# A change to a kernel

A Trainium2 kernel in raw Bass. Each change is traced through the code before it is run; then its result is given, and at the end why.

## The inputs

From the reference program:

~~~python
kernel_name = 'mk_prb_d2_jaxref_r8_19a2d9'
~~~

The reference program's inputs, by name, type and shape:

~~~text
L0_attn_x: float32 [8, 512, 128]
L0_attn_w_in: float32 [384, 128]
L0_attn_b_in: float32 [384]
L0_attn_w_out: float32 [128, 128]
L0_attn_b_out: float32 [128]
L0_ffn_weight_q: int8 [128, 128]
L0_ffn_weight_scale: float32 [128]
L0_ffn_bias: float32 [128]
L1_attn_Wk: float32 [128, 128]
L1_attn_bk: float32 [128]
L1_attn_Wq: float32 [128, 128]
L1_attn_bq: float32 [128]
L1_attn_Wv: float32 [128, 128]
L1_attn_bv: float32 [128]
L1_ffn_norm_scale: float32 [128]
L1_ffn_w_router: float32 [8, 128]
L1_ffn_w_up: float32 [8, 512, 128]
L1_ffn_w_down: float32 [8, 128, 256]
~~~

## The kernel

This version passes the check below. Parts that the changes do not touch are left out, as marked.

~~~python
from contextlib import ExitStack
import concourse.bass as bass
from concourse import mybir
F32 = mybir.dt.float32
BF16 = mybir.dt.bfloat16
I32 = mybir.dt.int32
U32 = mybir.dt.uint32
ALU = mybir.AluOpType
ACT = mybir.ActivationFunctionType
AX = mybir.AxisListType
P = 128
NB = 8
T = 512
NT = T // P
H = 16
HD = P // H
HG = 4
# ... lines 18 to 36 left out
def ahead(u, first):
    if first and u < UNITS // 2:
        return [(1 + u // 2, v) for v in ((4, 5), (6, 7), (0, 1), (2, 3))[u]]
# ... lines 40 to 46 stand in the diff
        return ctx.enter_context(nc.sbuf_tensor(name, shape, dt))
    def sem(name):
        return ctx.enter_context(nc.semaphore(name))
# ... lines 50 to 52 left out
    wq = sb("wq", [P, P], BF16)
    b_col = sb("b_col", [P, 2])
    bq_col = sb("bq_col", [P, 1])
    bv_row = sb("bv_row", [P, P])
    ws_row = sb("ws_row", [P, P])
# ... lines 58 to 64 stand in the diff
    mhalf = sb("mhalf", [P, NT])
    xb = sb("xb", [P, NT, P])
    stats = sb("stats", [P, NT, 6])
# ... lines 68 to 83 left out
    xnT = [sb(f"xnT{i}", [P, T]) for i in range(2)]
# ... lines 85 to 97 left out
    ctxT = sb("ctxT", [P, T])
    x1s = sb("x1s", [P, NT, P])
    A = [ctx.enter_context(nc.psum_tensor(f"A{i}", [P, 512], F32)) for i in range(2)]
    SB = [ctx.enter_context(nc.psum_tensor(f"SB{i}", [P, 2, 512], F32)) for i in range(2)]
    PV = ctx.enter_context(nc.psum_tensor("PV", [P, 512], F32))
# ... lines 103 to 115 stand in the diff
     dve_rec, dve_ctx, dve_x1,
     act_bq, act_xnT, act_xqT, act_qf, act_q1, act_q2, act_kf, act_k1, act_k2, act_exp, act_pv, act_mT, act_ctxT,
     pe_xnT, pe_q, pe_k, pe_xqT, pe_ffn, pe_v, pe_A, pe_B, pe_PV, pe_mT, pe_ctx, pe_ctxT, pe_out) = (
# ... lines 119 to 130 left out
    def _(sp):
        def wait(sem, value):
            sp.wait_ge(sem, value)
            if not isinstance(value, int):
                sp.sem_inc(sp_passed)
        xv = x.rearrange("b (i p) d -> b p i d", p=P)
        x1v = x1_dram.rearrange("b (i p) d -> b p i d", p=P)
        def load_x(g):
            sp.dma_start(xb[:], xv[g]).then_inc(dma_x, 16)
# ... lines 140 to 143 left out
        def load_q(g, pg):
            wait(dma_pq, 16 * (g + 1))
            for par in range(2):
                for n, count, part in QRUNS:
                    r0 = 64 * par + HD * n
                    src = parts_dram[g, 0, part].rearrange("(b d a) t -> b d (a t)", b=2, d=HD)[par]
                    sp.dma_start(Qs[pg][r0:r0 + count * HD, :, :].rearrange("r a t -> r (a t)"),
                                 src.unsqueeze(0).to_broadcast([count, HD, H // 2 * T])).then_inc(dma_stack, 16)
                r0 = 64 * par + MROW
                sp.dma_start(Qs[pg][r0:r0 + 2, :, :], Qs[pg][r0 + 2:r0 + 4, :, :]).then_inc(dma_stack, 16)
        def load_k(g, pg):
            wait(dma_pk, 16 * (g + 1))
            for par in range(2):
                for n, count in KRUNS:
                    r0 = 64 * par + HD * n
                    src = parts_dram[g, 1].rearrange("s (b d a) t -> b s d (a t)", b=2, d=HD)[par, 0:count]
                    heads = Ks[pg][r0:r0 + count * HD, par * H // 2:(par + 1) * H // 2, :]
                    sp.dma_start(heads.rearrange("r a t -> r (a t)"), src).then_inc(dma_stack, 16)
# ... lines 162 to 169 left out
        sp.dma_start(xb[:], xv[0]).then_inc(dma_x, 16)
        sp.dma_start(w_in[:], w_inT).then_inc(dma_w, 16)
        sp.dma_start(w_out[:], w_outT).then_inc(dma_w, 16)
        sp.dma_start(wq8[:], wqT).then_inc(dma_w, 16)
        sp.dma_start(b_col[:], b_in[0:2 * P].rearrange("(c p) -> p c", p=P),
                     allow_slow_non_contiguous=True).then_inc(dma_w, 16)
        for row, src in ((bv_row, b_in[2 * P:3 * P]), (ws_row, wscale), (bo_row, b_out), (fb_row, fbias)):
            sp.dma_start(row[:], src.partition_broadcast(P)).then_inc(dma_w, 16)
# ... lines 178 to 195 left out
        def body(b, p, first, last):
# ... lines 197 to 211 left out
            if not first:
                wait(dve_x1, b)
                sp.dma_start(x1v[b - 1], x1s[:]).then_inc(dma_x1, 16)
            place_max(STEPS * b + 3, 3, p)
            if not last:
                store_parts(b + 2, 0)
                place_max(STEPS * b + 4, 0, o)
                store_parts(b + 2, 1)
# ... lines 220 to 225 stand in the diff
        sp.dma_start(x1v[NB - 1], x1s[:]).then_inc(dma_x1, 16)
# ... lines 227 to 232 stand in the diff
            pool.wait_ge(sem, value)
            if not isinstance(value, int):
                pool.sem_inc(pool_passed)
        pool.memset(ident[:], 0.0).then_inc(pool_const, 1)
        pool.memset(ident16[:], 0.0).then_inc(pool_const, 1)
        pool.memset(mask_lo[:], 0.0).then_inc(pool_const, 1)
        pool.memset(mask_hi[:], 0.0).then_inc(pool_const, 1)
        pool.memset(mhalf[:], -0.5).then_inc(pool_const, 1)
        wait(pool_const, 5)
        for m in (ident, ident16):
            pool.affine_select(out=m[:], in_=m[:], compare_op=ALU.not_equal, fill=1.0, base=0,
                               pattern=[[-1, P]], channel_multiplier=1).then_inc(pool_const, 1)
        pool.affine_select(out=mask_lo[:], in_=mask_lo[:], compare_op=ALU.is_ge, fill=NEG, base=0,
                           pattern=[[1, P]], channel_multiplier=-1).then_inc(pool_const, 1)
        pool.affine_select(out=mask_hi[:], in_=mask_hi[:], compare_op=ALU.is_ge, fill=NEG, base=0,
                           pattern=[[-1, P]], channel_multiplier=1).then_inc(pool_const, 1)
# ... lines 249 to 253 left out
        def rstd_of(g):
            wait(dve_ag, NT * (g + 1))
            pool.tensor_scalar(veps[:], mv[:, :, 1], 1e-5, None, ALU.add).then_inc(pool_ve, 1)
            wait(pool_ve, g + 1)
            pool.tensor_tensor(rstd[:], veps[:], mhalf[:], ALU.pow).then_inc(pool_rs, 1)
        def base_x(g):
# ... lines 260 to 262 left out
            pool.tensor_tensor(base0[:], xb[:], xn[:], ALU.add).then_inc(pool_b0, 1)
# ... lines 264 to 280 left out
        def base_ffn(g):
# ... lines 282 to 285 left out
            pool.tensor_tensor(base2[:], base1[:], ffn[:], ALU.add).then_inc(pool_b2, 1)
# ... lines 287 to 292 left out
        def third(g, which):
            tile, r, done, second, last = ((qp, rq, pool_q3, act_q2, dma_pq), (kp, rk, pool_k3, act_k2, dma_pk))[which]
            wait(second, g + 1)
            if not (isinstance(g, int) and g == 0):
                wait(last, 16 * g)
            pool.tensor_tensor(tile[:, 2, :], r[:], tile[:, 1, :], ALU.subtract).then_inc(done, 1)
        def masks(b, hg, kt):
            wait(act_exp, SLOTS * b + UNITS * hg + 2 * kt + 2)
            if kt > 0:
                blk = Pb[:, kt, :, 0:P]
                pool.affine_select(out=blk, in_=blk, compare_op=ALU.is_ge, fill=0.0, base=0,
                                   pattern=[[0, HG], [1, P]], channel_multiplier=-1).then_inc(pool_mask, 1)
            if kt < NT - 1:
                w = window(kt)[1]
                blk = Pb[:, kt, :, w - P:w]
                pool.affine_select(out=blk, in_=blk, compare_op=ALU.is_ge, fill=0.0, base=0,
                                   pattern=[[0, HG], [-1, P]], channel_multiplier=1).then_inc(pool_mask, 1)
# ... lines 310 to 320 left out
        wait(dve_const, 2)
# ... lines 322 to 335 left out
        def body(b, p, first, last):
            g = b + 2
            for u in range(SLOTS):
# ... lines 339 to 358 left out
                    if u == 30:
                        base_ffn(g)
# ... lines 361 to 366 stand in the diff
        SC = float(HD) ** -0.5
        act.activation(bq_col[:], b_col[:, 0:1], ACT.Copy, scale=SC).then_inc(act_bq, 1)
        def evac_xnT(g, pg):
            act.wait_ge(pe_xnT, g + 1)
            act.activation(xnT[pg][:], misc[:], ACT.Copy).then_inc(act_xnT, 1)
# ... lines 372 to 399 left out
        def exp(b, u):
# ... lines 401 to 453 left out
    def _(dve):
        def bn(g, tiles):
            dve.wait_ge(dma_x, 16 * (g + 1))
            for i in tiles:
                nc.vector.bn_stats(stats[:, i, :], xb[:, i, :]).then_inc(dve_bn, 1)
# ... lines 459 to 464 left out
        def norm(g, tiles):
# ... lines 466 to 470 left out
            for i in tiles:
                nc.vector.tensor_scalar(xn[:, i, :], xb[:, i, :], mv[:, i, 0:1], rstd[:, i:i + 1],
                                        ALU.subtract, ALU.mult).then_inc(dve_xn, 1)
# ... lines 474 to 476 left out
        def scales(g):
# ... lines 478 to 480 left out
            nc.vector.tensor_scalar(xscale[:], amax[:], 1e-6, 1.0 / 127.0, ALU.max, ALU.mult).then_inc(dve_xs, 1)
            dve.wait_ge(dve_xs, g + 1)
            nc.vector.reciprocal(xrec[:], xscale[:]).then_inc(dve_xr, 1)
        def ffn_out(g, tiles):
# ... lines 485 to 488 left out
            for i in tiles:
                nc.vector.scalar_tensor_tensor(ffn[:, i, :], misc[:, i * P:(i + 1) * P], xscale[:, i:i + 1],
                                               ws_row[:], ALU.mult, ALU.mult).then_inc(dve_ffn, 1)
        def evac_v(g, pg):
            dve.wait_ge(pe_v, g + 1)
            if isinstance(g, int) and g == 0:
                dve.wait_ge(dve_const, 6)
            elif not (isinstance(g, int) and g == 1):
                dve.wait_ge(pe_PV, STEPS * NT * (g - 1))
            nc.vector.tensor_tensor(Va[pg][:, :, :, 0:HD], misc[:].rearrange("p (i h d) -> p i h d", i=NT, d=HD),
                                    bv_row[:].rearrange("p (h d) -> p h d", d=HD).unsqueeze(1)
                                    .to_broadcast([P, NT, H, HD]), ALU.add).then_inc(dve_v, 1)
# ... lines 501 to 506 left out
        def max_parts(step, par):
# ... lines 508 to 510 left out
            src = mneg[:, par, :].rearrange("p (q a b) -> p q b a", a=2, b=2)
            dst = mp[:, par, :, :].rearrange("p q (b s a) -> p q b s a", b=2, s=2)
            nc.vector.tensor_copy(dst[:, :, :, 0, :], src).then_inc(dve_mp, 1)
            dve.wait_ge(dve_mp, 2 * step + 1)
            nc.vector.tensor_tensor(dst[:, :, :, 1, :], src, dst[:, :, :, 0, :], ALU.subtract).then_inc(dve_mp, 1)
# ... lines 516 to 599 left out
    def _(pe):
# ... lines 601 to 694 left out
        pe.wait_ge(pool_const, 9)
        pe.wait_ge(dma_w, 16 * NCONST)
        pe.wait_ge(dve_const, 1)
# ... lines 698 to 701 left out
        pe.wait_ge(dve_const, 1)
# ... lines 703 to 772 left out
NE = 8
HID = 256
TOPK = 2
TOKENS = NB * T
# ... lines 777 to 797 stand in the diff
    dest_i = sb("dest_i", [P, NT * TOPK], I32)
    dest = sb("dest", [P, NT * TOPK])
    part_i = sb("part_i", [P, 1], I32)
    part_f = sb("part_f", [P, 1])
    tile_i = sb("tile_i", [1, NTILES], I32)
    tile_f = sb("tile_f", [1, NTILES])
    nine_i = sb("nine_i", [1, NE + 1], I32)
# ... lines 805 to 811 stand in the diff
    rstd = sb("l1_rstd", [P, NT])
    xn = [sb(f"l1_xn{i}", [P, NT, P]) for i in range(2)]
# ... lines 814 to 816 left out
    rr = [sb(f"l1_rr{i}", [P, NT]) for i in range(2)]
    base = [sb(f"l1_base{i}", [P, NT, P]) for i in range(2)]
    xnT = sb("l1_xnT", [P, T])
    qT = [sb(f"l1_qT{i}", [P, T]) for i in range(2)]
    kT = [sb(f"l1_kT{i}", [P, T]) for i in range(2)]
# ... lines 822 to 833 left out
    em = sb("em", [P, NT])
# ... lines 835 to 837 left out
    M = [sb(f"M{i}", [P, NT, NE], BF16) for i in range(2)]
    S = [sb(f"S{i}", [P, NE], BF16) for i in range(2)]
# ... lines 840 to 845 left out
    cnt = sb("cnt", [P, NE])
    padp = sb("padp", [P, NE])
    padi = sb("padi", [P, NE], U32)
# ... lines 849 to 856 left out
    oh9 = sb("oh9", [1, NTILES, NE + 1])
    pv9 = sb("pv9", [1, NTILES, NE + 1])
    bt = sb("bt", [1, NTILES])
    bt2 = sb("bt2", [1, NTILES])
    Sb = [ctx.enter_context(nc.psum_tensor(f"l1_S{i}", [P, 512], F32)) for i in range(NT)]
    XV = ctx.enter_context(nc.psum_tensor("l1_XV", [P, 512], F32))
    QK = ctx.enter_context(nc.psum_tensor("l1_QK", [P, 512], F32))
# ... lines 864 to 874 stand in the diff
    dve_const, dve_bn, dve_ag, dve_xn, dve_max, dve_v, dve_rec, dve_vs, dve_out, dve_payx, dve_ra, dve_rb, dve_fin = (
        s[n] for n in "cdve bn ag xn max v rec vs out payx ra rb fin".split())
# ... lines 877 to 884 stand in the diff
    def batches(eng, body):
        body(0, 0, False, 0)
# ... lines 887 to 890 left out
    block = ctx.enter_context(nc.Block())
    @block.sync
    def _(sp):
        def wait(sem, value):
            sp.wait_ge(sem, value)
# ... lines 896 to 918 stand in the diff
        wait(dma_ex, 32)
    @block.gpsimd
    def _(pool):
        def wait(sem, value):
# ... lines 923 to 942 stand in the diff
            wait(pool_ve, g + 1)
            pool.tensor_tensor(rstd[:], veps[:], mhalf[:], ALU.pow).then_inc(pool_rs, 1)
        def rms_of(g, pg):
            wait(act_sq, NT * (g + 1))
            pool.tensor_scalar(meps[:], ssq[:], 1.0 / P, 1e-6, ALU.mult, ALU.add).then_inc(pool_me, 1)
            wait(pool_me, g + 1)
            pool.tensor_tensor(rr[pg][:], meps[:], mhalf[:], ALU.pow).then_inc(pool_rr, 1)
        def base_of(g, pg):
# ... lines 951 to 953 left out
            pool.tensor_tensor(base[pg][:], xb[pg][:], xn[pg][:], ALU.add).then_inc(pool_base, 1)
        def scatter(g, p):
            wait(dve_rb, RB * (g + 1))
            wait(act_pay2, g + 1)
            for i in range(NT):
                for k in range(TOPK):
                    pool.indirect_dma_start(
# ... lines 961 to 966 stand in the diff
        def body(g, p, last, prior):
            if not last:
# ... lines 969 to 986 stand in the diff
            for i in range(NT):
                act.wait_ge(dve_xn, NT * g + i + 1)
                act.activation(junk[:, i, :], xn[pg][:, i, :], ACT.Square, accum_out=ssq[:, i:i + 1]).then_inc(act_sq, 1)
        def evac_xnT(g):
            act.wait_ge(pe_xnT, g + 1)
            act.activation(xnT[:], XV[:], ACT.Copy).then_inc(act_xnT, 1)
        def evac_q(g, pg):
            act.wait_ge(pe_q, g + 1)
            act.activation(qT[pg][:], QK[:], ACT.Identity, bias=bqs[:, 0:1], scale=ISC).then_inc(act_q, 1)
        def evac_k(g, pg):
            act.wait_ge(pe_k, g + 1)
            act.activation(kT[pg][:], QK[:], ACT.Identity, bias=bkc[:, 0:1]).then_inc(act_k, 1)
        def gate_exp(g):
            act.wait_ge(dve_ra, RA * (g + 1))
            act.wait_ge(dve_rb, RB * g)
            act.activation(em[:], dm[:], ACT.Exp).then_inc(act_em, 1)
# ... lines 1003 to 1012 left out
        def body(g, p, last, prior):
# ... lines 1014 to 1020 left out
            if not last:
                evac_xnT(g + 1)
                evac_q(g + 1, 1 - p)
                evac_k(g + 1, 1 - p)
                squares(g + 2, p)
                copy_rows(g + 1, 1 - p)
# ... lines 1027 to 1051 stand in the diff
                dve.wait_ge(dve_bn, NT * g + i + 1)
                if not isinstance(g, int):
                    dve.sem_inc(dve_passed)
                nc.vector.bn_aggr(mv[:, i, :], stats[:, i, :]).then_inc(dve_ag, 1)
        def norm_of(g, pg):
            dve.wait_ge(pool_rs, g + 1)
            for i in range(NT):
                nc.vector.tensor_scalar(xn[pg][:, i, :], xb[pg][:, i, :], mv[:, i, 0:1], rstd[:, i:i + 1],
                                        ALU.subtract, ALU.mult).then_inc(dve_xn, 1)
        def row_of(g, pg, before):
            dve.wait_ge(dma_rows[pg], 16 * TOPK * NT * before)
            dve.wait_ge(pool_rr, g + 1)
            dve.wait_ge(dve_xn, NT * (g + 1))
            for i in range(NT):
                nc.vector.scalar_tensor_tensor(pay[pg][:, 0, i, 0:P], xn[pg][:, i, :], rr[pg][:, i:i + 1], nsr[:],
                                               ALU.mult, ALU.mult).then_inc(dve_payx, 1)
        def evac_v(g, pg):
            dve.wait_ge(pe_v, g + 1)
            nc.vector.tensor_tensor(v[pg][:], XV[:].rearrange("p (i d) -> p i d", i=NT),
                                    bvr[:].unsqueeze(1).to_broadcast([P, NT, P]), ALU.add).then_inc(dve_v, 1)
        def route_a(g, pg):
            done = [RA * g]
            def step(ins, wait=True):
                ins.then_inc(dve_ra, 1)
                done[0] = done[0] + 1
                if wait:
                    dve.wait_ge(dve_ra, done[0])
                    if not isinstance(g, int):
                        dve.sem_inc(dve_passed)
            dve.wait_ge(pe_r, g + 1)
            dve.wait_ge(act_em, g)
            step(nc.vector.tensor_tensor(sc[:], RT[:, 0:NT * NE].rearrange("p (i e) -> p i e", e=NE),
                                         rr[pg][:].unsqueeze(2).to_broadcast([P, NT, NE]), ALU.mult))
# ... lines 1085 to 1087 left out
                step(nc.vector.max_index(ix[:, i, :], mx[:, i, :], sc[:, i, :]), i == NT - 1)
            step(nc.vector.tensor_copy(ixf[:], ix[:]))
            step(nc.vector.tensor_tensor(oh[pg][:], iota8[:].unsqueeze(1).unsqueeze(1).to_broadcast([P, NT, TOPK, NE]),
# ... lines 1091 to 1100 stand in the diff
            done = [RB * g]
            def step(ins, wait=True):
                ins.then_inc(dve_rb, 1)
                done[0] = done[0] + 1
                if wait:
                    dve.wait_ge(dve_rb, done[0])
            done[0] = done[0] + 1
            dve.wait_ge(dve_rb, done[0])
# ... lines 1109 to 1113 left out
            step(nc.vector.tensor_tensor(S[1 - p][:], S[p][:], msum[:], ALU.add), False)
            step(nc.vector.tensor_scalar(dest[:], dest[:], float(TOPK * T), None, ALU.add))
            dve.wait_ge(act_em, g + 1)
            step(nc.vector.tensor_scalar(den[:], em[:], 1.0, None, ALU.add))
            step(nc.vector.tensor_copy(
                pay[p][:, :, :, P + 1].bitcast(I32).rearrange("p k i -> p i k"),
# ... lines 1120 to 1131 stand in the diff
                dve.wait_ge(pe_S, NT * g + kt + 1)
# ... lines 1133 to 1140 stand in the diff
                dve.wait_ge(pe_out, g)
                nc.vector.reciprocal(srec[:, kt:kt + 1], ssum[:, kt:kt + 1]).then_inc(dve_rec, 1)
                dve.wait_ge(dve_rec, NT * g + kt + 1)
                dve.wait_ge(dve_v, g + 1)
                nc.vector.tensor_scalar(vs[:, kt, :], v[p][:, kt, :], srec[:, kt:kt + 1], ISC, ALU.mult, ALU.mult)\
                    .then_inc(dve_vs, 1)
            route_b(g, p)
            if not last:
                evac_v(g + 1, o)
                norm_of(g + 2, p)
                route_a(g + 1, o)
            dve.wait_ge(pe_out, g + 1)
            dve.wait_ge(pool_base, g + 1)
            nc.vector.tensor_tensor(x2b[:, bass.ds(g * NT, NT), :], OU[:].rearrange("p (i d) -> p i d", i=NT),
                                    base[p][:], ALU.add).then_inc(dve_out, 1)
# ... lines 1156 to 1171 stand in the diff
        step(nc.vector.tensor_reduce(cum[:], cprod[:], AX.X, ALU.add))
        step(nc.vector.tensor_tensor(cx[:], cum[:], nt_f[0:1, :], ALU.subtract))
        step(nc.vector.scalar_tensor_tensor(vals[:, 0:NE], cx[:], -float(P), ebase[0:1, :], ALU.mult, ALU.add), False)
        step(nc.vector.memset(vals[:, NE:NE + 1], float(NE * CAP)))
        step(nc.vector.tensor_tensor(le[:], cum[:].unsqueeze(1).to_broadcast([1, NTILES, NE]),
                                     tile_f[:].unsqueeze(2).to_broadcast([1, NTILES, NE]), ALU.is_le))
        step(nc.vector.tensor_reduce(et[:], le[:], AX.X, ALU.add))
        step(nc.vector.tensor_tensor(oh9[:], nine_f[:].unsqueeze(1).to_broadcast([1, NTILES, NE + 1]),
                                     et[:].unsqueeze(2).to_broadcast([1, NTILES, NE + 1]), ALU.is_equal))
        step(nc.vector.tensor_tensor(pv9[:], oh9[:], vals[:].unsqueeze(1).to_broadcast([1, NTILES, NE + 1]), ALU.mult))
        step(nc.vector.tensor_reduce(bt[:], pv9[:], AX.X, ALU.add))
        step(nc.vector.scalar_tensor_tensor(bt2[:], tile_f[:], float(P), bt[:], ALU.mult, ALU.add))
        step(nc.vector.tensor_scalar(tab[:, 0, :], bt2[:], float(NE * CAP), None, ALU.min), False)
# ... lines 1185 to 1202 stand in the diff
                for j in range(i):
# ... lines 1204 to 1209 stand in the diff
            nc.tensor.matmul(QK[:], wq[:], xnT[:], start=True, stop=True).then_inc(pe_q, 1)
        def k(g):
            pe.wait_ge(act_q, g + 1)
            nc.tensor.matmul(QK[:], wk[:], xnT[:], start=True, stop=True).then_inc(pe_k, 1)
# ... lines 1214 to 1218 left out
        def router(g):
            if not (isinstance(g, int) and g == 0):
                pe.wait_ge(dve_rb, RB * (g - 1) + 1)
            for i in range(NT):
                mm = nc.tensor.matmul(RT[:, i * NE:(i + 1) * NE], xnT[:, i * P:(i + 1) * P], wrs[:],
                                      start=True, stop=True)
            mm.then_inc(pe_r, 1)
        turn(0, 0)
# ... lines 1227 to 1232 stand in the diff
            pe.wait_ge(act_k, g + 1)
            pe.wait_ge(act_exp, NT * g)
# ... lines 1235 to 1241 stand in the diff
                values(g + 1)
                k(g + 1)
# ... lines 1244 to 1246 left out
            for i in range(NT):
                for kt in range(NT):
                    mm = nc.tensor.matmul(OU[:, i * P:(i + 1) * P], pr[:, kt, i * P:(i + 1) * P], vs[:, kt, :],
# ... lines 1250 to 1258 stand in the diff
        return ctx.enter_context(nc.semaphore(name))
    R = 8
    xt = [sb(f"xt{i}", [P, ROW]) for i in range(R)]
    xT = [sb(f"xT{i}", [P, P]) for i in range(2)]
    sg = [sb(f"sg{i}", [P, HID]) for i in range(2)]
# ... lines 1264 to 1276 stand in the diff
    def tiles(eng, body):
        body(0, 0)
        with eng.Fori(1, NTILES // R - 1) as i:
            body(i * R, i)
        body(NTILES - R, NTILES // R - 1)
# ... lines 1282 to 1287 left out
    def _(sp):
        def wait(sem, value):
            sp.wait_ge(sem, value)
            if not isinstance(value, int):
                sp.sem_inc(sp_passed)
        def load(t, r):
            row = sp.value_load(tab[0:1, 0, bass.ds(t, 1)], min_val=0, max_val=NE * CAP)
            sp.dma_start(xt[r][:], xs[bass.ds(row, P), :]).then_inc(dma_t[r], 16)
# ... lines 1296 to 1302 left out
    def _(pool):
        def wait(sem, value):
# ... lines 1305 to 1314 stand in the diff
                pool.indirect_dma_start(
                    out=yk[:, :], out_offset=bass.IndirectOffsetOnAxis(ap=xt[r][:, P + 1:P + 2].bitcast(U32), axis=0),
                    in_=y[r][:], in_offset=None, bounds_check=TOKENS * TOPK - 1, oob_is_err=False)\
                    .then_inc(dma_y[r], 16)
        tiles(pool, body)
        for r in range(R):
            wait(dma_y[r], 16 * (NTILES // R))
    @block.scalar
    def _(act):
        def evac_xT(t, r):
            act.wait_ge(pe_xT, t + 1)
            act.activation(xT[r % 2][:], XT[r % 2][:, 0:P], ACT.Copy).then_inc(act_xT, 1)
        def evac_y(t, r):
            act.wait_ge(pe_dn, t + 1)
            act.activation(y[r][:], DN[r % 2][:, 0:P], ACT.Copy).then_inc(act_y, 1)
        evac_xT(0, 0)
        def body(t0, i):
            for r in range(R):
# ... lines 1333 to 1337 left out
                act.wait_ge(pe_up, t + 1)
                if lag(t0, r, 2):
                    act.wait_ge(dve_h, t - 1)
                act.activation(sg[r % 2][:], UP[r % 2][:, HID:2 * HID], ACT.Silu).then_inc(act_silu, 1)
# ... lines 1342 to 1347 left out
    def _(dve):
        def turned(t, r):
            dve.wait_ge(pe_hT, t + 1)
            nc.vector.tensor_copy(hT[r % 2][:], HT[r % 2][:, 0:HID]).then_inc(dve_hT, 1)
        def body(t0, i):
            for r in range(R):
# ... lines 1354 to 1356 left out
                dve.wait_ge(act_silu, t + 1)
                nc.vector.scalar_tensor_tensor(h[r % 2][:], sg[r % 2][:], xt[r][:, P:P + 1], UP[r % 2][:, 0:HID],
                                               ALU.mult, ALU.mult).then_inc(dve_h, 1)
# ... lines 1360 to 1362 left out
    def _(pe):
        def turn(t, r, before):
            pe.wait_ge(dma_t[r], 16 * before)
            nc.tensor.transpose(XT[r % 2][:, 0:P], xt[r][:, 0:P], ident[:]).then_inc(pe_xT, 1)
        def expert_of(t):
            return pe.value_load(tab[0:1, 1, bass.ds(t, 1)], min_val=0, max_val=NE - 1)
        def turn_h(t, r, some):
            pe.wait_ge(dve_h, t + 1)
            if some:
                pe.wait_ge(dve_hT, t - 1)
            for j in range(2):
                mm = nc.tensor.transpose(HT[r % 2][:, j * P:(j + 1) * P], h[r % 2][:, j * P:(j + 1) * P], ident[:])
            mm.then_inc(pe_hT, 1)
        def down(t, r, some, e):
            pe.wait_ge(dve_hT, t + 1)
            if some:
                pe.wait_ge(act_y, t - 1)
            for j in range(2):
                mm = nc.tensor.matmul(DN[r % 2][:, 0:P], hT[r % 2][:, j * P:(j + 1) * P],
# ... lines 1382 to 1388 stand in the diff
            for r in range(R):
                t = t0 + r
                pe.wait_ge(act_xT, t + 1)
                if lag(t0, r, 2):
                    pe.wait_ge(dve_h, t - 1)
                nc.tensor.matmul(UP[r % 2][:], xT[r % 2][:],
                                 w_up[:, bass.ds(experts_of[r], 1), :].rearrange("p a d -> p (a d)"),
                                 start=True, stop=True).then_inc(pe_up, 1)
# ... lines 1397 to 1410 left out
def combine(nc, ctx, yk, x2b, out):
# ... lines 1412 to 1414 left out
    loaded = [ctx.enter_context(nc.semaphore(f"cb_load{b}")) for b in range(NB)]
    added, done, stored = (ctx.enter_context(nc.semaphore("cb_" + n)) for n in ("added", "done", "stored"))
# ... lines 1417 to 1424 left out
    def _(dve):
        for b in range(NB):
            dve.wait_ge(loaded[b], 16)
            nc.vector.tensor_tensor(ysum[:, b], yb[:, b, :, 0, :], yb[:, b, :, 1, :], ALU.add).then_inc(added, 1)
            dve.wait_ge(added, b + 1)
            nc.vector.tensor_tensor(res[:, b], ysum[:, b], x2b[:, b * NT:(b + 1) * NT, :], ALU.add).then_inc(done, 1)
# ... lines 1431 to 1436 left out
def build(nc, x, w_inT, b_in, w_outT, b_out, wqT, wscale, fbias, WqT, bq, WkT, bk, WvT, bv, nscale, wrT,
          w_up_in, w_dn_in, out):
# ... lines 1439 to 1457 stand in the diff
    import numpy as np
    qk = w[:2 * P].reshape((2, H // 2, 2, HD) + w.shape[1:])
    return np.concatenate([np.moveaxis(qk, 1, 3).reshape((2 * P,) + w.shape[1:]), w[2 * P:]])
# ... lines 1461 to 1483 left out
~~~

## The check

Each version is built for the chip and then run in the instruction-level simulator with its race detector on. The run must end, and the outputs must be finite and agree with the reference within bounds. A version can fail by a data race, a semaphore race, a deadlock, NaN or inf, wrong values, a read of memory that it has not written, or a refusal by the build. The simulator fills memory that was never written with NaN and refuses most reads of bytes that still belong to an earlier tile. The race detector takes semaphore waits and drains, with what follows from them, as order. Queue order serves between TensorE's matmuls and transposes, except in the row-tile case below; on another engine it does not order a compute instruction's write after an earlier compute instruction's read, whatever the distance. It also counts as data races, when nothing orders them, two engines on one PSUM bank and 32-partition quadrant, reads included; two matmuls from different row tiles of one tiling mode into one bank and quadrant; and two Pool instructions in which different Q7 cores both read or both write the same 16 partitions, the cores being counted from each operand's start partition. A wait on an engine's compute instruction covers its earlier compute instructions. Most reads of SBUF or PSUM bytes last written under another tensor's name are refused, padding included.

## Change 1, to the kernel above

~~~diff
--- before.py
+++ after.py
@@ -40,7 +40,7 @@
     return [(2, u % UNITS)]
 def k_slot(h):
     return h % 2 * (H // 2) + h // 2
-def layer0(nc, ctx, x, w_inT, b_in, w_outT, b_out, wqT, wscale, fbias, x1_dram):
+def layer0(nc, ctx, x, w_inT, b_in, w_outT, b_out, wqT, wscale, fbias, x1_dram, buf, later):
     parts_dram = nc.dram_tensor("parts_dram", [NB + 1, 2, 3, P, T], BF16).ap()
     base_dram = nc.dram_tensor("base_dram", [NB + 1, P, NT, P], F32).ap()
     def sb(name, shape, dt=F32):
@@ -58,7 +58,7 @@
     bo_row = sb("bo_row", [P, P])
     fb_row = sb("fb_row", [P, P])
     bsum_row = sb("bsum_row", [P, P])
-    ident = sb("ident", [P, P])
+    ident = buf["ident"]
     ident16 = sb("ident16", [P, P], BF16)
     mask_lo = sb("mask_lo", [P, P], BF16)
     mask_hi = sb("mask_hi", [P, P], BF16)
@@ -103,13 +103,13 @@
     misc = ctx.enter_context(nc.psum_tensor("misc", [P, 512], F32))
     misc16 = misc[:, 0:256].bitcast(BF16)
     sp_passed, pool_passed, dve_passed = sem("sp_passed"), sem("pool_passed"), sem("dve_passed")
-    names = """dma_w dma_x dma_base_r dma_base_w dma_pq dma_pk dma_stack dma_m dma_x1
+    names = """dma_w dma_x dma_base_r dma_base_w dma_pq dma_pk dma_stack dma_m dma_x1 dma_later pool_later
     pool_const pool_fill dve_fill pool_rs pool_ve pool_t1 pool_t2 pool_xq pool_b0 pool_b1 pool_b2 pool_rq pool_q3 pool_rk pool_k3
     pool_mask dve_const dve_bn dve_ag dve_xn dve_amax dve_xs dve_xr dve_ffn dve_max dve_mp dve_v dve_rec dve_ctx dve_x1
     act_bq act_xnT act_xqT act_qf act_q1 act_q2 act_kf act_k1 act_k2 act_exp act_pv act_mT act_ctxT
     pe_xnT pe_q pe_k pe_xqT pe_ffn pe_v pe_A pe_B pe_PV pe_mT pe_ctx pe_ctxT pe_out""".split()
     s = {n: sem(n) for n in names}
-    (dma_w, dma_x, dma_base_r, dma_base_w, dma_pq, dma_pk, dma_stack, dma_m, dma_x1,
+    (dma_w, dma_x, dma_base_r, dma_base_w, dma_pq, dma_pk, dma_stack, dma_m, dma_x1, dma_later, pool_later,
      pool_const, pool_fill, dve_fill, pool_rs, pool_ve, pool_t1, pool_t2, pool_xq, pool_b0, pool_b1, pool_b2,
      pool_rq, pool_q3, pool_rk, pool_k3,
      pool_mask, dve_const, dve_bn, dve_ag, dve_xn, dve_amax, dve_xs, dve_xr, dve_ffn, dve_max, dve_mp, dve_v,
@@ -220,6 +220,11 @@
                 wait(pool_b2, b + 3)
                 sp.dma_start(base_dram[b + 2], base2[:]).then_inc(dma_base_w, 16)
         batches(sp, body)
+        wait(dma_x1, 16 * 2)
+        for i in range(2):
+            sp.dma_start(buf["xb"][i][:], x1v[i]).then_inc(dma_later, 16)
+        for dst, src in later:
+            sp.dma_start(dst[:], src).then_inc(dma_later, 16)
         wait(dve_x1, NB - 1)
         sp.dma_start(base_r[:], base_dram[NB - 1]).then_inc(dma_base_r, 16)
         wait(dve_x1, NB)
@@ -227,6 +232,7 @@
         wait(dma_x1, 16 * NB)
         wait(dma_base_w, 16 * (NB + 1))
         wait(dma_stack, 16 * NLOAD * NB)
+        wait(dma_later, 16 * (2 + len(later)))
     @block.gpsimd
     def _(pool):
         def wait(sem, value):
@@ -361,6 +367,11 @@
                 if u % 2 == 1:
                     masks(b, u // UNITS, (u % UNITS) // 2)
         batches(pool, body)
+        for dst, value in ((buf["tri"], 1.0), (buf["ones"], 1.0), (buf["mhalf"], -0.5)):
+            pool.memset(dst[:], value).then_inc(pool_later, 1)
+        wait(pool_later, 3)
+        pool.affine_select(out=buf["tri"][:], in_=buf["tri"][:], compare_op=ALU.is_gt, fill=0.0, base=0,
+                           pattern=[[1, P]], channel_multiplier=-1).then_inc(pool_later, 1)
     @block.scalar
     def _(act):
         act.wait_ge(dma_w, 16 * NCONST)
@@ -777,21 +788,28 @@
 ROW = P + 2
 CAP = TOKENS + P
 NTILES = -(-(TOKENS * TOPK + NE * (P - 1)) // P // 8) * 8
-def layer1(nc, ctx, x1, WqT, bq, WkT, bk, WvT, bv, nscale, wrT, xs, x2b, tab, w_up, w_dn, w_up_in, w_dn_in):
+def layer1_inputs(nc, ctx):
+    def sb(name, shape, dt=F32):
+        return ctx.enter_context(nc.sbuf_tensor("l1_" + name, shape, dt))
+    buf = {n: sb(n, [P, P]) for n in ("wq", "wk", "wv", "bvr", "nsr")}
+    buf.update({n: sb(n, [P, 1]) for n in ("bqc", "bkc", "nsc")})
+    buf["wr"] = sb("wr", [P, NE])
+    buf["ident"] = sb("ident", [P, P])
+    buf["tri"] = sb("tri", [P, P], BF16)
+    buf["ones"] = sb("ones", [P, P], BF16)
+    buf["mhalf"] = sb("mhalf", [P, NT])
+    buf["xb"] = [sb(f"xb{i}", [P, NT, P]) for i in range(2)]
+    return buf
+def layer1(nc, ctx, x1, buf, xs, x2b, tab, w_up, w_dn, w_up_in, w_dn_in):
     def sb(name, shape, dt=F32):
         return ctx.enter_context(nc.sbuf_tensor(name, shape, dt))
     def sem(name):
         return ctx.enter_context(nc.semaphore(name))
-    wq, wk, wv = (sb(n, [P, P]) for n in ("l1_wq", "l1_wk", "l1_wv"))
-    bqc, bqs, bkc, nsc = (sb(n, [P, 1]) for n in ("l1_bq", "l1_bqs", "l1_bk", "l1_ns"))
-    bvr = sb("l1_bv", [P, P])
-    nsr = sb("l1_nsr", [P, P])
-    wr = sb("l1_wr", [P, NE])
+    wq, wk, wv, bvr, nsr, bqc, bkc, nsc, wr = (
+        buf[n] for n in ("wq", "wk", "wv", "bvr", "nsr", "bqc", "bkc", "nsc", "wr"))
+    ident, tri, ones, mhalf, xb = (buf[n] for n in ("ident", "tri", "ones", "mhalf", "xb"))
+    bqs = sb("l1_bqs", [P, 1])
     wrs = sb("l1_wrs", [P, NE])
-    ident = sb("l1_ident", [P, P])
-    tri = sb("l1_tri", [P, P], BF16)
-    ones = sb("l1_ones", [P, P], BF16)
-    mhalf = sb("l1_mhalf", [P, NT])
     iota8i = sb("iota8i", [P, NE], I32)
     iota8 = sb("iota8", [P, NE])
     ebase = sb("ebase", [P, NE])
@@ -805,7 +823,6 @@
     nine_f = sb("nine_f", [1, NE + 1])
     upto = sb("upto", [1, NE, NE])
     padrow = sb("padrow", [P, ROW])
-    xb = [sb(f"l1_xb{i}", [P, NT, P]) for i in range(2)]
     stats = sb("l1_stats", [P, NT, 6])
     mv = sb("l1_mv", [P, NT, 2])
     veps = sb("l1_veps", [P, NT])
@@ -864,11 +881,11 @@
     RT = ctx.enter_context(nc.psum_tensor("l1_RT", [P, 512], F32))
     OU = ctx.enter_context(nc.psum_tensor("l1_OU", [P, 512], F32))
     sp_passed, pool_passed, dve_passed = (sem("l1s_passed_" + n) for n in ("sp", "pool", "dve"))
-    names = """w x pad_hw const cdve ve rs rms_e rr base pay2 sq xnT qT kT exp em bqs
+    names = """x pad_hw const cdve ve rs rms_e rr base pay2 sq xnT qT kT exp em bqs
         bn ag xn max v rec vs out payx ra rb fin
         p_xnT p_q p_k p_v p_r p_rank p_S p_out p_cnt sc_dma pad_dma""".split()
     s = {n: sem("l1s_" + n) for n in names}
-    dma_w, dma_x, dma_pad_hw, dma_ex = s["w"], s["x"], s["pad_hw"], sem("l1s_ex")
+    dma_x, dma_pad_hw, dma_ex = s["x"], s["pad_hw"], sem("l1s_ex")
     pool_const, pool_ve, pool_rs, pool_me, pool_rr, pool_base = (s[n] for n in "const ve rs rms_e rr base".split())
     act_pay2, act_sq, act_xnT, act_q, act_k, act_exp, act_em, act_bqs = (
         s[n] for n in "pay2 sq xnT qT kT exp em bqs".split())
@@ -877,8 +894,7 @@
     pe_xnT, pe_q, pe_k, pe_v, pe_r, pe_rank, pe_S, pe_out, pe_cnt = (
         s[n] for n in "p_xnT p_q p_k p_v p_r p_rank p_S p_out p_cnt".split())
     dma_rows, dma_pads = [sem(f"l1s_rows{i}") for i in range(2)], s["pad_dma"]
-    NW = 11
-    NCP = 11
+    NCP = 5
     RA = 13
     RB = 11
     ISC = float(P) ** -0.5
@@ -896,23 +912,15 @@
             if not isinstance(value, int):
                 sp.sem_inc(sp_passed)
         xv = x1.rearrange("b (i p) d -> b p i d", p=P)
-        sp.dma_start(xb[0][:], xv[0]).then_inc(dma_x, 16)
-        for dst, src in ((wq, WqT), (wk, WkT), (wv, WvT), (wr, wrT)):
-            sp.dma_start(dst[:], src).then_inc(dma_w, 16)
-        for dst, src in ((bqc, bq), (bkc, bk), (nsc, nscale)):
-            sp.dma_start(dst[:], src.rearrange("(p a) -> p a", a=1)).then_inc(dma_w, 16)
-        for dst, src in ((bvr, bv), (nsr, nscale)):
-            sp.dma_start(dst[:], src.partition_broadcast(P)).then_inc(dma_w, 16)
-        wait(dma_x, 16)
-        sp.dma_start(xb[1][:], xv[1]).then_inc(dma_x, 16)
         sp.dma_start(w_up[:], w_up_in).then_inc(dma_ex, 16)
         sp.dma_start(w_dn[:], w_dn_in).then_inc(dma_ex, 16)
-        wait(dve_const, 4)
+        wait(dve_const, 2)
         sp.dma_start(xs[NE * CAP:NE * CAP + P, :], padrow[:]).then_inc(dma_pad_hw, 16)
         def body(g, p, last, prior):
             if not last:
                 wait(pool_base, g + 1)
-                wait(dma_x, 16 * (g + 2))
+                if not (isinstance(g, int) and g == 0):
+                    wait(dma_x, 16 * g)
                 sp.dma_start(xb[p][:], xv[(g + 2) % NB]).then_inc(dma_x, 16)
         batches(sp, body)
         wait(dma_pad_hw, 16)
@@ -923,20 +931,6 @@
             pool.wait_ge(sem, value)
             if not isinstance(value, int):
                 pool.sem_inc(pool_passed)
-        pool.memset(ident[:], 0.0).then_inc(pool_const, 1)
-        pool.memset(tri[:], 1.0).then_inc(pool_const, 1)
-        pool.memset(ones[:], 1.0).then_inc(pool_const, 1)
-        pool.memset(mhalf[:], -0.5).then_inc(pool_const, 1)
-        wait(pool_const, 4)
-        pool.affine_select(out=ident[:], in_=ident[:], compare_op=ALU.not_equal, fill=1.0, base=0,
-                           pattern=[[-1, P]], channel_multiplier=1).then_inc(pool_const, 1)
-        pool.affine_select(out=tri[:], in_=tri[:], compare_op=ALU.is_gt, fill=0.0, base=0,
-                           pattern=[[1, P]], channel_multiplier=-1).then_inc(pool_const, 1)
-        pool.iota(iota8i[:], [[1, NE]], base=0, channel_multiplier=0).then_inc(pool_const, 1)
-        pool.iota(dest_i[:], [[TOPK * P, NT], [1, TOPK]], base=0, channel_multiplier=TOPK).then_inc(pool_const, 1)
-        pool.iota(part_i[:], [[1, 1]], base=0, channel_multiplier=1).then_inc(pool_const, 1)
-        pool.iota(tile_i[:], [[1, NTILES]], base=0, channel_multiplier=0).then_inc(pool_const, 1)
-        pool.iota(nine_i[:], [[1, NE + 1]], base=0, channel_multiplier=0).then_inc(pool_const, 1)
         def rstd_of(g):
             wait(dve_ag, NT * (g + 1))
             pool.tensor_scalar(veps[:], mv[:, :, 1], 1e-5, None, ALU.add).then_inc(pool_ve, 1)
@@ -961,6 +955,11 @@
                         out=xs[:, :], out_offset=bass.IndirectOffsetOnAxis(ap=pos[p][:, i, k:k + 1], axis=0),
                         in_=pay[p][:, k, i, :], in_offset=None).then_inc(dma_rows[p], 16)
         rstd_of(0)
+        pool.iota(iota8i[:], [[1, NE]], base=0, channel_multiplier=0).then_inc(pool_const, 1)
+        pool.iota(dest_i[:], [[TOPK * P, NT], [1, TOPK]], base=0, channel_multiplier=TOPK).then_inc(pool_const, 1)
+        pool.iota(part_i[:], [[1, 1]], base=0, channel_multiplier=1).then_inc(pool_const, 1)
+        pool.iota(tile_i[:], [[1, NTILES]], base=0, channel_multiplier=0).then_inc(pool_const, 1)
+        pool.iota(nine_i[:], [[1, NE + 1]], base=0, channel_multiplier=0).then_inc(pool_const, 1)
         rms_of(0, 0)
         rstd_of(1)
         base_of(0, 0)
@@ -969,18 +968,19 @@
                 rms_of(g + 1, 1 - p)
                 rstd_of(g + 2)
                 base_of(g + 1, 1 - p)
+            else:
+                wait(dve_fin, 3)
+                for e in range(NE):
+                    pool.indirect_dma_start(
+                        out=xs[:, :], out_offset=bass.IndirectOffsetOnAxis(ap=padi[:, e:e + 1], axis=0),
+                        in_=padrow[:], in_offset=None).then_inc(dma_pads, 16)
             scatter(g, p)
         batches(pool, body)
-        wait(dve_fin, 3)
-        for e in range(NE):
-            pool.indirect_dma_start(out=xs[:, :], out_offset=bass.IndirectOffsetOnAxis(ap=padi[:, e:e + 1], axis=0),
-                                    in_=padrow[:], in_offset=None).then_inc(dma_pads, 16)
         for rows in dma_rows:
             wait(rows, 16 * TOPK * NT * NB // 2)
         wait(dma_pads, 16 * NE)
     @block.scalar
     def _(act):
-        act.wait_ge(dma_w, 16 * 9)
         act.activation(bqs[:], bqc[:], ACT.Copy, scale=ISC).then_inc(act_bqs, 1)
         def squares(g, pg):
             act.wait_ge(pool_rr, g)
@@ -1027,25 +1027,11 @@
         batches(act, body)
     @block.vector
     def _(dve):
-        dve.wait_ge(pool_const, NCP)
-        nc.vector.tensor_copy(iota8[:], iota8i[:]).then_inc(dve_const, 1)
-        nc.vector.tensor_scalar(ebase[:], iota8i[:], float(CAP), None, ALU.mult).then_inc(dve_const, 1)
-        nc.vector.memset(padrow[:], 0.0).then_inc(dve_const, 1)
-        dve.wait_ge(dve_const, 3)
-        nc.vector.memset(padrow[:, P + 1:P + 2].bitcast(I32), TOKENS * TOPK).then_inc(dve_const, 1)
-        nc.vector.tensor_scalar(dest[:], dest_i[:], -float(TOPK * T), None, ALU.add).then_inc(dve_const, 1)
-        nc.vector.tensor_copy(part_f[:], part_i[:]).then_inc(dve_const, 1)
-        nc.vector.tensor_copy(tile_f[:], tile_i[:]).then_inc(dve_const, 1)
-        nc.vector.tensor_copy(nine_f[:], nine_i[:]).then_inc(dve_const, 1)
-        nc.vector.memset(S[0][:], 0.0).then_inc(dve_const, 1)
-        nc.vector.tensor_tensor(upto[:], iota8[0:1, :].unsqueeze(1).to_broadcast([1, NE, NE]),
-                                iota8[0:1, :].unsqueeze(2).to_broadcast([1, NE, NE]), ALU.is_le).then_inc(dve_const, 1)
-        dve.wait_ge(dma_w, 16 * 9)
-        nc.vector.tensor_scalar(wrs[:], wr[:], nsc[:, 0:1], None, ALU.mult).then_inc(dve_const, 1)
-        dve.wait_ge(dve_const, 11)
         def stat(g, pg):
-            dve.wait_ge(dma_x, 16 * (g + 1))
-            dve.wait_ge(pool_ve, g)
+            if not (isinstance(g, int) and g < 2):
+                dve.wait_ge(dma_x, 16 * (g - 1))
+            if not (isinstance(g, int) and g == 0):
+                dve.wait_ge(pool_ve, g)
             for i in range(NT):
                 nc.vector.bn_stats(stats[:, i, :], xb[pg][:, i, :]).then_inc(dve_bn, 1)
             for i in range(NT):
@@ -1091,10 +1077,12 @@
                                          ixf[:, :, 0:TOPK].unsqueeze(3).to_broadcast([P, NT, TOPK, NE]), ALU.is_equal))
             step(nc.vector.tensor_tensor(M[pg][:], oh[pg][:, :, 0, :], oh[pg][:, :, 1, :], ALU.add), False)
             step(nc.vector.tensor_tensor(dm[:], mx[:, :, 1], mx[:, :, 0], ALU.subtract))
-            assert True
-        def ranks(g):
+        def ranks(g, last):
             dve.wait_ge(pe_rank, g + 1)
-            dve.wait_ge(dve_rb, RB * g)
+            if last:
+                dve.wait_ge(pe_cnt, 1)
+            if not (isinstance(g, int) and g == 0):
+                dve.wait_ge(dve_rb, RB * g)
             nc.vector.tensor_tensor(Re[:], RT[:, 64:64 + NT * NE].rearrange("p (i e) -> p i e", e=NE),
                                     ebase[:].unsqueeze(1).to_broadcast([P, NT, NE]), ALU.add).then_inc(dve_rb, 1)
         def route_b(g, p):
@@ -1120,12 +1108,40 @@
                 dest[:].rearrange("p (i k) -> p i k", k=TOPK)))
             step(nc.vector.reciprocal(pay[p][:, 0, :, P], den[:]))
             step(nc.vector.tensor_tensor(pay[p][:, 1, :, P], em[:], pay[p][:, 0, :, P], ALU.mult), False)
-        for g in range(2):
-            stat(g, g)
-            norm_of(g, g)
+        stat(0, 0)
+        nc.vector.memset(padrow[:], 0.0).then_inc(dve_const, 1)
+        dve.wait_ge(dve_const, 1)
+        nc.vector.memset(padrow[:, P + 1:P + 2].bitcast(I32), TOKENS * TOPK).then_inc(dve_const, 1)
+        nc.vector.tensor_scalar(wrs[:], wr[:], nsc[:, 0:1], None, ALU.mult).then_inc(dve_const, 1)
+        norm_of(0, 0)
+        stat(1, 1)
+        dve.wait_ge(pool_const, NCP)
+        nc.vector.tensor_copy(iota8[:], iota8i[:]).then_inc(dve_const, 1)
+        nc.vector.tensor_scalar(ebase[:], iota8i[:], float(CAP), None, ALU.mult).then_inc(dve_const, 1)
+        nc.vector.tensor_scalar(dest[:], dest_i[:], -float(TOPK * T), None, ALU.add).then_inc(dve_const, 1)
+        nc.vector.tensor_copy(part_f[:], part_i[:]).then_inc(dve_const, 1)
+        nc.vector.tensor_copy(tile_f[:], tile_i[:]).then_inc(dve_const, 1)
+        nc.vector.tensor_copy(nine_f[:], nine_i[:]).then_inc(dve_const, 1)
+        nc.vector.memset(S[0][:], 0.0).then_inc(dve_const, 1)
+        dve.wait_ge(dve_const, 10)
+        nc.vector.tensor_tensor(upto[:], iota8[0:1, :].unsqueeze(1).to_broadcast([1, NE, NE]),
+                                iota8[0:1, :].unsqueeze(2).to_broadcast([1, NE, NE]), ALU.is_le).then_inc(dve_const, 1)
+        norm_of(1, 1)
+        dve.wait_ge(dve_const, 11)
         row_of(0, 0, 0)
         evac_v(0, 0)
         route_a(0, 0)
+        fin = [0]
+        def step(ins, wait=True):
+            ins.then_inc(dve_fin, 1)
+            fin[0] += 1
+            if wait:
+                dve.wait_ge(dve_fin, fin[0])
+        def rows_to_pad():
+            dve.wait_ge(pe_cnt, 1)
+            step(nc.vector.tensor_copy(cnt[:], RT[:, 128:128 + NE]))
+            step(nc.vector.scalar_tensor_tensor(padp[:], cnt[:], part_f[:, 0:1], ebase[:], ALU.add, ALU.add))
+            step(nc.vector.tensor_copy(padi[:], padp[:]), False)
         def body(g, p, last, prior):
             o = 1 - p
             for kt in range(NT):
@@ -1133,8 +1149,10 @@
                 dve.wait_ge(act_exp, NT * g)
                 nc.vector.tensor_reduce(mneg[:, kt:kt + 1], Sb[kt][:], AX.X, ALU.max, negate=True)\
                     .then_inc(dve_max, 1)
-            ranks(g)
-            if not last:
+            ranks(g, last)
+            if last:
+                rows_to_pad()
+            else:
                 stat(g + 2, p)
             for kt in range(NT):
                 dve.wait_ge(act_exp, NT * g + kt + 1)
@@ -1156,16 +1174,6 @@
             if not last:
                 row_of(g + 1, o, prior)
         batches(dve, body)
-        fin = [0]
-        def step(ins, wait=True):
-            ins.then_inc(dve_fin, 1)
-            fin[0] += 1
-            if wait:
-                dve.wait_ge(dve_fin, fin[0])
-        dve.wait_ge(pe_cnt, 1)
-        step(nc.vector.tensor_copy(cnt[:], RT[:, 128:128 + NE]))
-        step(nc.vector.scalar_tensor_tensor(padp[:], cnt[:], part_f[:, 0:1], ebase[:], ALU.add, ALU.add))
-        step(nc.vector.tensor_copy(padi[:], padp[:]), False)
         step(nc.vector.tensor_scalar(nt_a[:], cnt[:], 1.0 / P, (P - 1) / P - (P - 1) / (2 * P), ALU.mult, ALU.add))
         step(nc.vector.tensor_scalar(nt_f[:], nt_a[:], MAGIC, MAGIC, ALU.add, ALU.subtract))
         step(nc.vector.tensor_tensor(cprod[:], upto[:], nt_f[0:1, :].unsqueeze(1).to_broadcast([1, NE, NE]), ALU.mult))
@@ -1185,18 +1193,16 @@
         step(nc.vector.tensor_scalar(tab[:, 1, :], et[:], float(NE - 1), None, ALU.min))
     @block.tensor
     def _(pe):
-        pe.wait_ge(pool_const, NCP)
-        pe.wait_ge(dma_w, 16 * 9)
-        pe.wait_ge(dve_const, 11)
         def turn(g, pg):
             pe.wait_ge(dve_xn, NT * (g + 1))
             pe.wait_ge(dve_v, g)
             for i in range(NT):
                 mm = nc.tensor.transpose(XV[:, i * P:(i + 1) * P], xn[pg][:, i, :], ident[:])
             mm.then_inc(pe_xnT, 1)
-        def rank(g, p):
+        def rank(g, p, last):
             pe.wait_ge(dve_ra, RA * (g + 1))
-            pe.wait_ge(dve_rb, RB * g)
+            if not (isinstance(g, int) and g == 0):
+                pe.wait_ge(dve_rb, RB * g)
             for i in range(NT):
                 out = RT[:, 64 + i * NE:64 + (i + 1) * NE]
                 nc.tensor.matmul(out, tri[:], M[p][:, i, :], start=True, stop=False)
@@ -1204,6 +1210,11 @@
                     nc.tensor.matmul(out, ones[:], M[p][:, j, :], start=False, stop=False)
                 mm = nc.tensor.matmul(out, ones[:], S[p][:], start=False, stop=True)
             mm.then_inc(pe_rank, 1)
+            if last:
+                out = RT[:, 128:128 + NE]
+                for j in range(NT):
+                    nc.tensor.matmul(out, ones[:], M[p][:, j, :], start=j == 0, stop=False)
+                nc.tensor.matmul(out, ones[:], S[p][:], start=False, stop=True).then_inc(pe_cnt, 1)
         def q(g):
             pe.wait_ge(act_xnT, g + 1)
             pe.wait_ge(act_k, g)
@@ -1227,6 +1238,7 @@
         q(0)
         values(0)
         k(0)
+        pe.wait_ge(dve_const, 3)
         router(0)
         def body(g, p, last, prior):
             o = 1 - p
@@ -1235,7 +1247,7 @@
             for kt in range(NT):
                 nc.tensor.matmul(Sb[kt][:], kT[p][:, kt * P:(kt + 1) * P], qT[p][:], start=True, stop=True)\
                     .then_inc(pe_S, 1)
-            rank(g, p)
+            rank(g, p, last)
             if not last:
                 turn(g + 1, o)
                 q(g + 1)
@@ -1250,9 +1262,7 @@
                                           start=kt == 0, stop=kt == NT - 1)
             mm.then_inc(pe_out, 1)
         batches(pe, body)
-        pe.wait_ge(dve_rb, RB * NB)
-        nc.tensor.matmul(RT[:, 128:128 + NE], ones[:], S[0][:], start=True, stop=True).then_inc(pe_cnt, 1)
-def experts(nc, ctx, xs, yk, w_up, w_dn, tab):
+def experts(nc, ctx, xs, yk, w_up, w_dn, tab, ident):
     def sb(name, shape, dt=F32):
         return ctx.enter_context(nc.sbuf_tensor(name, shape, dt))
     def sem(name):
@@ -1264,13 +1274,12 @@
     h = [sb(f"h{i}", [P, HID]) for i in range(2)]
     hT = [sb(f"hT{i}", [P, HID]) for i in range(2)]
     y = [sb(f"y{i}", [P, P]) for i in range(R)]
-    ident = sb("ex_ident", [P, P])
     XT = [ctx.enter_context(nc.psum_tensor(f"XT{i}", [P, 512], F32)) for i in range(2)]
     UP = [ctx.enter_context(nc.psum_tensor(f"UP{i}", [P, 512], F32)) for i in range(2)]
     HT = [ctx.enter_context(nc.psum_tensor(f"HT{i}", [P, 512], F32)) for i in range(2)]
     DN = [ctx.enter_context(nc.psum_tensor(f"DN{i}", [P, 512], F32)) for i in range(2)]
-    dma_w, id_ready, act_xT, act_silu, act_y, dve_h, dve_hT, pe_xT, pe_up, pe_hT, pe_dn = (
-        sem("ex_" + n) for n in "w id xT silu yo h hT pxT pup phT pdn".split())
+    act_xT, act_silu, act_y, dve_h, dve_hT, pe_xT, pe_up, pe_hT, pe_dn = (
+        sem("ex_" + n) for n in "xT silu yo h hT pxT pup phT pdn".split())
     sp_passed, pool_passed = sem("ex_sp_passed"), sem("ex_pool_passed")
     dma_t = [sem(f"ex_t{i}") for i in range(R)]
     dma_y = [sem(f"ex_y{i}") for i in range(R)]
@@ -1305,10 +1314,6 @@
             pool.wait_ge(sem, value)
             if not isinstance(value, int):
                 pool.sem_inc(pool_passed)
-        pool.memset(ident[:], 0.0).then_inc(id_ready, 1)
-        wait(id_ready, 1)
-        pool.affine_select(out=ident[:], in_=ident[:], compare_op=ALU.not_equal, fill=1.0, base=0,
-                           pattern=[[-1, P]], channel_multiplier=1).then_inc(id_ready, 1)
         def body(t0, i):
             for r in range(R):
                 wait(act_y, t0 + r + 1)
@@ -1382,7 +1387,6 @@
                                       w_dn[:, bass.ds(e * 2 + j, 1), :].rearrange("p a d -> p (a d)"),
                                       start=j == 0, stop=j == 1)
             mm.then_inc(pe_dn, 1)
-        pe.wait_ge(id_ready, 2)
         turn(0, 0, 1)
         def body(t0, i):
             experts_of = {0: expert_of(t0)}
@@ -1439,19 +1443,24 @@
     x1 = nc.dram_tensor("x1_dram", [NB, T, P], F32).ap()
     xs = nc.dram_tensor("expert_rows", [NE * CAP + P, ROW], F32).ap()
     yk = nc.dram_tensor("results", [TOKENS * TOPK, P], F32).ap()
-    with ExitStack() as ctx:
-        layer0(nc, ctx, x, w_inT, b_in, w_outT, b_out, wqT, wscale, fbias, x1)
     with ExitStack() as outer:
         def sb(name, shape, dt=F32):
             return outer.enter_context(nc.sbuf_tensor(name, shape, dt))
+        buf = layer1_inputs(nc, outer)
+        column = {"bqc": bq, "bkc": bk, "nsc": nscale}
+        later = [(buf[n], src) for n, src in (("wq", WqT), ("wk", WkT), ("wv", WvT), ("wr", wrT))]
+        later += [(buf[n], column[n].rearrange("(p a) -> p a", a=1)) for n in column]
+        later += [(buf[n], src.partition_broadcast(P)) for n, src in (("bvr", bv), ("nsr", nscale))]
+        with ExitStack() as ctx:
+            layer0(nc, ctx, x, w_inT, b_in, w_outT, b_out, wqT, wscale, fbias, x1, buf, later)
         x2b = sb("x2b", [P, NB * NT, P])
         tab = sb("tab", [1, 2, NTILES], I32)
         w_up = sb("w_up", [P, NE, 2 * HID])
         w_dn = sb("w_dn", [P, NE * 2, P])
         with ExitStack() as ctx:
-            layer1(nc, ctx, x1, WqT, bq, WkT, bk, WvT, bv, nscale, wrT, xs, x2b, tab, w_up, w_dn, w_up_in, w_dn_in)
+            layer1(nc, ctx, x1, buf, xs, x2b, tab, w_up, w_dn, w_up_in, w_dn_in)
         with ExitStack() as ctx:
-            experts(nc, ctx, xs, yk, w_up, w_dn, tab)
+            experts(nc, ctx, xs, yk, w_up, w_dn, tab, buf["ident"])
         with ExitStack() as ctx:
             combine(nc, ctx, yk, x2b, out)
 def by_parity(w):
~~~

### Trace

1. Hunks in order.
- `layer0` takes `buf, later`; its `ident` becomes `buf["ident"]`.
- New semaphores `dma_later`, `pool_later`.
- Layer0 SP, after `batches`: `wait(dma_x1, 32)`, two loads `x1v[i]` into `buf["xb"][i]`, nine loads from `later`, a final `wait(dma_later, 16 * 11)`.
- Layer0 Pool tail: memsets of `tri`, `ones`, `mhalf`; `affine_select` on `tri`.
- `layer1_inputs` allocates the shared SBUF tensors; layer1 drops its own, drops `dma_w`, sets `NCP = 5`.
- Layer1 SP: initial loads removed, `wait(dve_const, 2)`, body wait `dma_x >= 16 * g`.
- Layer1 Pool: constants removed, five iotas after `rstd_of(0)`, pad scatter moved into the last trip.
- ACT: `dma_w` wait removed.
- DVE: prologue reordered; waits in `stat` and `ranks` changed; `rows_to_pad` in the last trip.
- PE: opening waits removed; count matmuls into `RT[:, 128:136]` in `rank(last)`; `dve_const >= 3` before `router(0)`.
- `experts` uses the shared `ident`; `build` nests the stacks.

2. `wait(dma_x1, 16 * 2)`: can different increments meet it? The body stores `x1v[b - 1]` for b = 1..7 after `wait(dve_x1, b)`, so seven DMAs reach 112 before this wait. The Trainium skill, "DMA: Bandwidth & Descriptors", warns that DMAs in flight on one semaphore can fill each other's count. All stores read the single `x1s`, which DVE rewrites per batch; that reuse needs a wait on `dma_x1` per batch, and store b is issued after `dve_x1 >= b`. If DVE waits there, store 2 follows completion of stores 0 and 1, and 32 means exactly those two. The DVE lines 516 to 599 are left out, so the printed lines show no fault and do not prove the order either.

3. Cross-block order. SP's last line waits `dma_later >= 176` = 16 × (2 + 4 + 3 + 2), matching eleven DMAs. The Pool `affine_select` on `tri` follows `wait(pool_later, 3)`, which covers the three memsets; no wait on 4 is printed. `tri` is first read in `rank(0)`, and `mhalf` in `rstd_of(0)`, already covered by the wait for 3 on Pool. For `tri`, `wq`, `bqc` and `xb` the order comes from the end of layer0's `Block`. That boundary is also what orders the final `tab` write of layer1, whose `step` is waited on only by DVE, before `sp.value_load(tab...)` in `experts`, and what lets the PSUM banks be reallocated. The boundary therefore acts as an order for the engines' compute instructions; SP's loads are covered by its wait on `dma_later` before the boundary. All are read under the `l1_` names they were written under.

4. SBUF growth during layer0, per partition: five [P,P] fp32 2560 B, `xb` 4096 B, `tri` and `ones` 512 B, small ones under 100 B; `ident` only moves. About 7.2 KiB. Layer0's total cannot be formed, as lines 68 to 97 are left out. Layer1 and `experts` hold about the same or 7 KiB more.

5. Layer1 `dma_x`. The load in trip g is number g+1 and carries batch g+2, raising the count to 16(g+1). `stat(g+2)` waits 16(g+2−1) = 16(g+1): trip 0 needs 16, trip 3 needs 64, trip 6 needs 112. SP trip g waits 16g, so only one load is in flight. Overwrite of `xb[p]` still follows `wait(pool_base, g + 1)`. `stat(0)` and `stat(1)` need no DMA wait after step 3.

6. `dve_const` count: padrow zero 1, padrow index 2, `wrs` 3, `iota8` 4, `ebase` 5, `dest` 6, `part_f` 7, `tile_f` 8, `nine_f` 9, `S[0]` 10, `upto` 11. SP needs 2 for `padrow`: right. PE needs 3 for `wrs`: right. `upto` reads `iota8` after `wait_ge(dve_const, 10)`. `wait_ge(dve_const, 11)` precedes `route_a(0)`.

7. Prologue deadlock? DVE `stat(0)` gives `dve_ag = 4`; Pool `rstd_of(0)` gives `pool_ve = pool_rs = 1`, then iotas give `pool_const = 5`. `norm_of(0)` runs; `stat(1)` needs `pool_ve >= 1`. Pool `rms_of(0)` needs `act_sq = 4`, which needs `dve_xn` 1..4, supplied. `rstd_of(1)` needs `dve_ag = 8`, supplied before DVE waits for `pool_const`. `norm_of(1)` gets `pool_rs = 2`. No cycle.

8. `rstd` and `mv` reuse: `rstd_of(1)` rewrites `rstd` after `dve_ag >= 8`, an instruction later than `norm_of(0)`, so covered. Does `bn_aggr` of `stat(1)` overwrite `mv` while `norm_of(0)` reads it? It waits `dve_bn >= 4 + i + 1`, a `bn_stats` issued after `norm_of(0)`, and a wait covers earlier instructions. `stats` is rewritten after `pool_ve >= 1`, which follows `dve_ag >= 4`.

9. PE without opening waits. `rank(0)` reads `S[0]` and `M[0]` after `dve_ra >= 13`, reached by instructions after the memset of `S[0]`. The dropped waits `dve_rb >= 0` and `pool_ve >= 0` were empty.

10. RT bank, last trip g = 7. PE raises `pe_rank` to 8, then writes columns 128:136 of the same bank. Could DVE read `RT[:, 64:96]` meanwhile? `if last: dve.wait_ge(pe_cnt, 1)` closes it. Earlier DVE reads of RT (`route_a(7)`, `ranks(6)`) lie before `dve_ra >= 104`. No `router` runs in the last trip. `pe_cnt` depends only on `dve_ra >= 104` and `dve_rb >= 77`, both produced in trip 6, so no cycle.

11. Accumulation bits. The Trainium skill, "PSUM — Partial Sum Buffer", states that a first matmul clears bits, not data, over the bank, and that matmuls complete in program order. The rank groups are finished when `start=j == 0` fires, so their data stay. The group sums four `M[p]` tiles and `S[p]`, five matmuls, [128,128] bf16 by [128,8] bf16. The old code read `S[0]` = `S[1] + msum` after batch 7; the new sum is ones·(S[1] + ΣM[1]), the same count if `msum` sums `M` over tiles (line left out), accumulated in fp32. `S[0]` is rewritten by `route_b(7)`, while PE now reads only `S[1]`.

12. `rows_to_pad`: `cnt` (fin 1, waited), `padp` (2, waited), `padi` (3). It is traced once, as `last` is a Python flag. Inner `step` names in `route_a` and `route_b` are local. The tail `nt_a` is fin 4 and reads `cnt`, waited at 1. Pool waits `dve_fin >= 3`, reached before `route_b(7)`, so `scatter(7)` is not blocked for ever.

13. Pad scatter against row scatters. The removed position had the pads after all scatters were issued, without a completion wait. Pad rows are `e*CAP + cnt[e] + p`; real rows are below `e*CAP + cnt[e]`, since `cnt` includes batch 7. With cnt ≤ 4096 and p ≤ 127 the row stays below (e+1)·4224. Disjoint from real rows, from each other, and from rows `NE*CAP` onward. `padi` is read after its wait; final waits 16·8 and 16·2·4·4 are unchanged.

14. `experts`: `ident` was finished at layer0's `pool_const` and lives on `outer`; removing `id_ready` loses nothing else.

15. Weighing. No printed line shows a fault. The riskiest new access is the count group in RT beside DVE's rank read, closed by `dve.wait_ge(pe_cnt, 1)`. Open risks are the mid-count wait on `dma_x1` (step 2) and layer0's space (step 4), both resting on unseen lines. The forecast is a pass.

Verdict before the run: it passes the check (chance of passing: 72 in 100).

### Result

The version passed the check.

## Why change 1 passed

A near version failed with a data race:

~~~text
PsumBankConflict: PSUM bank conflict (core 0): DVE READ(l1_RT) and the earlier PE WRITE(l1_RT) both use PSUM bank 6, partitions 0-31, and nothing orders them: the earlier instruction is PE instruction #3155 and engine DVE is only synchronized with PE instructions through #3150.
Prior Instruction I-7070 :  PE Matmult out=[dt.float32@l1_RT_set+128:[[512, 128], [1, 8]]] in=[dt.bfloat16@S1_set:[[8, 128], [1, 8]], dt.bfloat16@l1_ones_set:[[128, 128], [1, 128]]] start_tensor_calc=False stop_tensor_calc=True tile_size=(128, 128) tile_position=(0, 0)  update:S[l1s_p_cnt]++1
[cut]
~~~

From that version to this one:

~~~diff
--- before.py
+++ after.py
@@ -1078,7 +1078,10 @@
             step(nc.vector.tensor_tensor(M[pg][:], oh[pg][:, :, 0, :], oh[pg][:, :, 1, :], ALU.add), False)
             step(nc.vector.tensor_tensor(dm[:], mx[:, :, 1], mx[:, :, 0], ALU.subtract))
-        def ranks(g):
+        def ranks(g, last):
             dve.wait_ge(pe_rank, g + 1)
-            dve.wait_ge(dve_rb, RB * g)
+            if last:
+                dve.wait_ge(pe_cnt, 1)
+            if not (isinstance(g, int) and g == 0):
+                dve.wait_ge(dve_rb, RB * g)
             nc.vector.tensor_tensor(Re[:], RT[:, 64:64 + NT * NE].rearrange("p (i e) -> p i e", e=NE),
                                     ebase[:].unsqueeze(1).to_broadcast([P, NT, NE]), ALU.add).then_inc(dve_rb, 1)
@@ -1147,5 +1150,5 @@
                 nc.vector.tensor_reduce(mneg[:, kt:kt + 1], Sb[kt][:], AX.X, ALU.max, negate=True)\
                     .then_inc(dve_max, 1)
-            ranks(g)
+            ranks(g, last)
             if last:
                 rows_to_pad()
~~~

The riskiest new access is the count group moved into `rank(g, p, last)`. On the last trip, g = 7, `mm.then_inc(pe_rank, 1)` raises `pe_rank` to 8. PE then issues five more matmuls into `RT[:, 128:128 + NE]`, which lies in the same 512-column fp32 bank that `ranks` reads at `RT[:, 64:64 + NT * NE]`.

The deciding rule is in the Trainium skill, "PSUM — Partial Sum Buffer": two engines on one bank and quadrant collide even at disjoint columns. The message applies the same rule.

The line that keeps it right is `if last: dve.wait_ge(pe_cnt, 1)`. The last count matmul increments `pe_cnt`, so the read follows all five.

The near version lacked that line. Its message names the prior instruction I-7070, a write to `l1_RT` at offset 128 from `S1` and `l1_ones` that updates `l1s_p_cnt`. It is PE #3155, while DVE was synchronized only through #3150. The gap of five matches four `M[p]` matmuls plus one `S[p]` matmul. The DVE read is cut from the message. The diff touches only `ranks` and its call, and the one RT read in `ranks` is the `Re` add; the other line changed there only skips the empty wait `dve_rb >= 0` at g = 0.

The kernel before the change was safe because its count matmul waited on `dve_rb >= RB * NB`. A run on the chip: not run.

The trace in hindsight. Step 10 decided it: it paired the count matmuls with DVE's rank read of RT and closed them with `dve.wait_ge(pe_cnt, 1)`. Three details are off, none of them deciding. Step 2 says that seven DMAs reach 112 before the wait, but the printed lines show only that they are issued by then. Step 4's sum is 2560 + 4096 + 512 + 60 = 7228 B, about 7.1 KiB, not 7.2. Step 10's "only" omits PE's waits `act_k >= 8` and `act_exp >= 28`, which stand before `rank` in the last trip.

Steps 2, 4 and 11 rested on left-out lines: the reuse wait for `x1s`, layer0's allocations and the definition of `msum`. Step 3 inferred the order at the `Block` boundary from the `tab` handoff rather than from a printed line. Step 7 took the ACT prologue call of `squares` as given, unprinted.

The pass settles that layer0 fits and, for the simulator only, that `wait(dma_x1, 16 * 2)` raised no semaphore race, that `tri` is ordered, and that the outputs, which rest on the count, agree with the reference.

To carry over. When matmuls are moved to follow an existing PE increment and write a PSUM bank and 32-partition quadrant that another engine reads, check that the two are ordered, for example that the reader waits on the last new matmul's semaphore or that the new matmuls wait for the read, even where the columns are disjoint.
